# A change to a kernel

A Trainium2 kernel in raw Bass. Each change is traced through the code before it is run; then its result is given, and at the end why.

## The inputs

From the reference program:

~~~python
kernel_name = 'mk_prb_d2_jaxref_r8_f5b2c4'
~~~

The reference program's inputs, by name, type and shape:

~~~text
L0_attn_x: float32 [16, 256, 128]
L0_attn_Wq: float32 [128, 128]
L0_attn_Wk: float32 [128, 128]
L0_attn_Wv: float32 [128, 128]
L0_attn_Wo: float32 [128, 128]
L0_ffn_Wg: float32 [128, 8]
L0_ffn_bg: float32 [8]
L0_ffn_W1: float32 [8, 128, 512]
L0_ffn_b1: float32 [8, 512]
L0_ffn_W2: float32 [8, 512, 128]
L0_ffn_b2: float32 [8, 128]
L1_attn_w_qkv: float32 [128, 384]
L1_attn_w_proj: float32 [128, 128]
L1_attn_b_proj: float32 [128]
L1_ffn_W_r: float32 [128, 128]
L1_ffn_W_k: float32 [128, 128]
L1_ffn_W_v: float32 [128, 128]
L1_ffn_mu_r: float32 [128]
L1_ffn_mu_k: float32 [128]
~~~

## The kernel

This version passes the check below. Parts that the changes do not touch are left out, as marked.

~~~python
from contextlib import ExitStack
import numpy as np
import concourse.bass as bass
from concourse import mybir
P = 128
D = 128
H, DH = 16, 8
B, T = 16, 256
TOK = B * T
NT = TOK // P
GT = 4
NG = NT // GT
NE, HID, TOPK = 8, 512, 2
NC = HID // P
NS = TOK * TOPK // P + NE - 1
EPS_LN, EPS_DEN, EPS_GATE = 1e-5, 1e-6, 1e-8
BIG = 3.0e38
# ... lines 18 to 24 stand in the diff
    _at += _n
NCONST = _at
def constant_table():
    c = np.zeros((P, NCONST), np.float32)
    row, col = np.arange(P)[:, None], np.arange(P)[None, :]
    def put(name, a):
        lo, hi = CONSTS[name]
        c[:, lo:hi] = a
    put("ident", row == col)
# ... lines 34 to 40 stand in the diff
    ang = (np.arange(T, dtype=np.float32)[:, None] * inv[None, :].astype(np.float32)).astype(np.float32)
    cos, sin = np.cos(ang), np.sin(ang)
    cos = np.tile(np.concatenate([cos, cos], 1), (1, 2 * H))
    sin = np.tile(np.concatenate([sin, -sin], 1), (1, 2 * H))
    put("cos", cos.reshape(2, P, 2 * D).transpose(1, 0, 2).reshape(P, -1))
    put("sin", sin.reshape(2, P, 2 * D).transpose(1, 0, 2).reshape(P, -1))
    put("first", NE - np.arange(NE))
    put("tile_no", 1 + np.arange(NT))
    put("pair_no", 2 * row + np.arange(TOPK))
    put("slot_row", TOK * TOPK + 256 + row + P * np.arange(NS))
    return c
def build(nc, x_in, Wq, Wk, Wv, Wo, Wg, bg, W1, b1, W2, b2, w_qkv, w_proj, b_proj, W_r, W_k, W_v,
# ... lines 53 to 55 left out
    ds = bass.ds
    st = ExitStack()
    def sbuf(name, shape, dt=f32):
        return st.enter_context(nc.sbuf_tensor(name, shape, dt))
    def sem(name):
        return st.enter_context(nc.semaphore(name))
# ... lines 62 to 64 left out
    def const(name):
        lo, hi = CONSTS[name]
        return cst[:, lo:hi]
    ident = const("ident")
    x_sb = sbuf("x_sb", [P, NT, D])
    xn = [sbuf(f"xn{p}", [P, GT, D]) for p in range(2)]
# ... lines 71 to 76 left out
    wT = sbuf("wT", [P, 7, P])
    wg_sb = sbuf("wg_sb", [P, NE])
    wqkv2 = sbuf("wqkv2", [P, 3 * D])
    wproj = sbuf("wproj", [P, D])
    mu = sbuf("mu", [P, 2])
# ... lines 82 to 86 left out
    bias3 = sbuf("bias3", [3, NBIAS], bf16)
    ones_bf = sbuf("ones_bf", [P, P], bf16)
# ... lines 89 to 91 left out
    mv = [sbuf(f"mv{p}", [P, GT, 2]) for p in range(2)]
    ve = [sbuf(f"ve{p}", [P, GT]) for p in range(2)]
    rstd = [sbuf(f"rstd{p}", [P, GT]) for p in range(2)]
    mhalf = sbuf("mhalf", [P, GT])
    eps_ln = sbuf("eps_ln", [P, GT])
# ... lines 97 to 127 left out
    hid = [sbuf(f"hid{n}", [P, HID]) for n in range(2)]
    hidT = [sbuf(f"hidT{n}", [P, NC, P]) for n in range(2)]
    outer = [sbuf(f"outer{r}", [P, H * DH * DH])[:, :] for r in range(2)]
    cq = sbuf("cq", [P, H * DH * DH])[:, :]
    att = sbuf("att", [P, 5, D])
# ... lines 133 to 141 stand in the diff
    bias_in, bias_split, bias_rows = sem("bias_in"), sem("bias_split"), sem("bias_rows")
    small_ready, pool_const = sem("small_ready"), sem("pool_const")
    ln_stats, ln_mv, ve_ready, rstd_ready = sem("ln_stats"), sem("ln_mv"), sem("ve_ready"), sem("rstd_ready")
    xn_ready, xT_ps, xT_ready = sem("xn_ready"), sem("xT_ps"), sem("xT_ready")
    xn_saved = [sem("xn_saved0"), sem("xn_saved1")]
    lg_ps, lg_ready, qkv_ps, qkv_raw = sem("lg_ps"), sem("lg_ready"), sem("qkv_ps"), sem("qkv_raw")
    route, gate_in, gate_exp = sem("route"), sem("gate_in"), sem("gate_exp")
    rank_in, rank_ps = sem("rank_in"), sem("rank_ps")
    hot_half = sem("hot_half")
    hot_ready, tab_ps, exp_ready, idx_ready = sem("hot_ready"), sem("tab_ps"), sem("exp_ready"), sem("idx_ready")
    sine_ready, cosine_ready, rot_ready, phi_parts, phi_ready = (
        sem("sine_ready"), sem("cosine_ready"), sem("rot_ready"), sem("phi_parts"), sem("phi_ready"))
    xg_in = [sem(f"xg_in{n}") for n in range(NX)]
    xgT_ps, xgT_ready, up_ps, gelu_ready = sem("xgT_ps"), sem("xgT_ready"), sem("up_ps"), sem("gelu_ready")
    hT_ps, hT_ready, down_ps, ye_ready = sem("hT_ps"), sem("hT_ready"), sem("down_ps"), sem("ye_ready")
    ye_out = [sem(f"ye_out{n}") for n in range(NX)]
    outer_ready, cum_ps, cq_ready, num_ready, y_ready = (
        sem("outer_ready"), sem("cum_ps"), sem("cq_ready"), sem("num_ready"), sem("y_ready"))
    den_ready, rden_ready, yT_ps, yT_ready, o_ps, o_ready, x_attn = (
        sem("den_ready"), sem("rden_ready"), sem("yT_ps"), sem("yT_ready"), sem("o_ps"), sem("o_ready"), sem("x_attn"))
    ITS = NG // 2
    def after_first(it):
        return not (isinstance(it, int) and it == 0)
# ... lines 165 to 167 left out
    def stats1_vector(v, g, p):
        for k in range(GT):
            last = nc.vector.bn_stats(stats[p][:, k, :], x_sb[:, ds(g * GT + k, 1), :])
        last.then_inc(ln_stats, 1)
        wait_alone(v, ln_stats, g + 1)
        for k in range(GT):
            last = nc.vector.bn_aggr(mv[p][:, k, :], stats[p][:, k, :])
        last.then_inc(ln_mv, 1)
    def norm1_vector(v, g, p):
        v.wait_ge(rstd_ready, g + 1)
        if not (isinstance(g, int) and g < 2):
            v.wait_ge(xT_ps, g - 1)
            v.wait_ge(xn_saved[p], (g // 2) * 16)
        for k in range(GT):
            last = nc.vector.tensor_scalar(xn[p][:, k, :], x_sb[:, ds(g * GT + k, 1), :].rearrange("p a d -> p (a d)"),
                                           mv[p][:, k, 0:1], rstd[p][:, k:k + 1], ALU.subtract, ALU.mult)
        last.then_inc(xn_ready, 1)
    def rstd_pool(pool, g, p):
        pool.wait_ge(ln_mv, g + 1)
        nc.gpsimd.tensor_tensor(ve[p][:, :], mv[p][:, :, 1], eps_ln[:, :], ALU.add).then_inc(ve_ready, 1)
        pool.wait_ge(ve_ready, g + 1)
        nc.gpsimd.tensor_tensor(rstd[p][:, :], ve[p][:, :], mhalf[:, :], ALU.pow).then_inc(rstd_ready, 1)
    def xT_tensor(pe, g, p):
        pe.wait_ge(xn_ready, g + 1)
        if not (isinstance(g, int) and g < 2):
            pe.wait_ge(xT_ready, g - 1)
        for k in range(GT):
            last = nc.tensor.transpose(ps[p][:, k * P:(k + 1) * P], xn[p][:, k, :], ident)
        last.then_inc(xT_ps, 1)
    def project1_tensor(pe, g, p):
        pe.wait_ge(xT_ready, g + 1)
        if not (isinstance(g, int) and g < 2):
# ... lines 200 to 210 left out
    def xT_scalar(act, g, p):
# ... lines 212 to 214 left out
        nc.scalar.copy(xT[p][:, :, :].rearrange("p a b -> p (a b)"), ps[p]).then_inc(xT_ready, 1)
# ... lines 216 to 223 left out
    def ahead_by_one(eng, first, then, between=None):
# ... lines 225 to 248 left out
    def xg_transpose(pe, base, s, shared=None):
# ... lines 250 to 256 left out
        nc.tensor.transpose(ps[6][:, 0:P], xg[n][:, :], ident).then_inc(xgT_ps, 1)
# ... lines 258 to 286 left out
    def out_copy(act, base, s):
# ... lines 288 to 291 left out
        nc.scalar.copy(ye[n][:, :], ps[7][:, 0:D]).then_inc(ye_ready, 1)
    def xgT_copy(act, base, s):
# ... lines 294 to 297 left out
        nc.scalar.copy(xgT[p][:, :], ps[6][:, 0:P]).then_inc(xgT_ready, 1)
# ... lines 299 to 304 left out
    def hidT_copy(act, base, s):
# ... lines 306 to 309 left out
        nc.scalar.copy(hidT[p][:, :, :].rearrange("p a b -> p (a b)"), ps[5]).then_inc(hT_ready, 1)
    def expert_scalar(act, base, s, last=NS, between=None):
# ... lines 312 to 323 left out
    def sine(pool, b, p):
# ... lines 325 to 328 left out
        nc.gpsimd.tensor_tensor(rot_e[p][:, :].rearrange("p (t c) -> p t c", t=2), tiles_of(b),
                                const("sin").rearrange("p (t c) -> p t c", t=2), ALU.mult).then_inc(sine_ready, 1)
    def rotary(v, b, p):
        if not (isinstance(b, int) and b < 2):
            v.wait_ge(phi_ready, b - 1)
        nc.vector.tensor_tensor(rot[p][:, :].rearrange("p (t c) -> p t c", t=2), tiles_of(b),
                                const("cos").rearrange("p (t c) -> p t c", t=2), ALU.mult).then_inc(cosine_ready, 1)
# ... lines 336 to 342 left out
    def exp_relu(act, b, p):
        act.wait_ge(rot_ready, b + 1)
        nc.scalar.activation(rot_e[p][:, :], rot[p][:, :], ACT.Exp)
        nc.scalar.activation(rot[p][:, :], rot[p][:, :], ACT.Relu).then_inc(phi_parts, 1)
    def phi(v, b, p):
        v.wait_ge(phi_parts, b + 1)
        nc.vector.scalar_tensor_tensor(out=tiles_of(b), in0=rot_e[p][:, :].rearrange("p (t c) -> p t c", t=2), scalar=1.0,
                                       in1=rot[p][:, :].rearrange("p (t c) -> p t c", t=2),
                                       op0=ALU.min, op1=ALU.add).then_inc(phi_ready, 1)
    def attn_outer(v, b, r):
# ... lines 353 to 359 left out
        nc.vector.tensor_tensor(outer[r].rearrange("p (h d e) -> p h d e", d=DH, e=DH),
                                k.unsqueeze(3).broadcast_to([P, H, DH, DH]),
                                vv.unsqueeze(2).broadcast_to([P, H, DH, DH]), ALU.mult).then_inc(outer_ready, 1)
    def attn_cumsum(pe, b, r):
        i = b * 2 + r
        pe.wait_ge(outer_ready, i + 1)
        if not (isinstance(i, int) and i == 0):
            pe.wait_ge(cq_ready, i * 2)
        for half in range(2):
            cols = slice(half * 512, half * 512 + 512)
            nc.tensor.matmul(ps[half], const("tri_incl"), outer[r][:, cols], start=True, stop=(r == 0))
            if r:
                nc.tensor.matmul(ps[half], const("ones"), outer[0][:, cols], start=False, stop=True)
        last = nc.tensor.matmul(ps[2][:, 0:D], const("tri_incl"), qkv3[:, ds(i, 1), D:2 * D],
                                start=True, stop=(r == 0))
        if r:
            last = nc.tensor.matmul(ps[2][:, 0:D], const("ones"), qkv3[:, ds(i - 1, 1), D:2 * D],
                                    start=False, stop=True)
        last.then_inc(cum_ps, 1)
    def attn_apply(v, b, r):
        i = b * 2 + r
        q = qkv3[:, ds(i, 1), 0:D].rearrange("p a c -> p (a c)")
        v.wait_ge(cum_ps, i + 1)
        nc.vector.tensor_tensor(cqk, ps[2][:, 0:D], q, ALU.mult).then_inc(cq_ready, 1)
        for half in range(2):
            last = nc.vector.tensor_tensor(
                cq[:, half * 512:half * 512 + 512].rearrange("p (c e) -> p c e", e=DH),
                ps[half].rearrange("p (c e) -> p c e", e=DH),
                qkv3[:, ds(i, 1), half * 64:half * 64 + 64].rearrange("p a c -> p (a c)").unsqueeze(2).broadcast_to([P, 64, DH]),
                ALU.mult)
        last.then_inc(cq_ready, 1)
    def attn_divide(v, i):
        v.wait_ge(cq_ready, i * 2 + 1)
        nc.vector.tensor_reduce(den, cqk.rearrange("p (h d) -> p h d", d=DH), AX.X, ALU.add).then_inc(den_ready, 1)
# ... lines 394 to 396 left out
        nc.vector.reciprocal(rden, den).then_inc(rden_ready, 1)
        v.wait_ge(cq_ready, i * 2 + 2)
        nc.vector.tensor_reduce(num.rearrange("p (h e) -> p h e", e=DH),
                                cq.rearrange("p (h d e) -> p h e d", d=DH, e=DH), AX.X, ALU.add).then_inc(num_ready, 1)
        v.wait_ge(num_ready, i + 1)
        v.wait_ge(rden_ready, i + 1)
        if not (isinstance(i, int) and i == 0):
            v.wait_ge(yT_ps, i)
        nc.vector.tensor_tensor(y_tok.rearrange("p (h e) -> p h e", e=DH), num.rearrange("p (h e) -> p h e", e=DH),
                                rden.unsqueeze(2).broadcast_to([P, H, DH]), ALU.mult).then_inc(y_ready, 1)
    def attn_transpose(pe, i, j):
        pe.wait_ge(y_ready, i + 1)
        pe.wait_ge(xgT_ready, j)
        nc.tensor.transpose(ps[6][:, P:2 * P], y_tok, ident).then_inc(yT_ps, 1)
    def attn_project(pe, i, j):
        pe.wait_ge(yT_ready, i + 1)
        pe.wait_ge(ye_ready, j)
        nc.tensor.matmul(ps[7][:, 0:D], yT0, wT[:, 3, :], start=True, stop=True).then_inc(o_ps, 1)
    def attn_yT(act, i):
        act.wait_ge(yT_ps, i + 1)
        if not (isinstance(i, int) and i == 0):
            act.wait_ge(o_ps, i)
        nc.scalar.copy(yT0, ps[6][:, P:2 * P]).then_inc(yT_ready, 1)
    def attn_o(act, i):
        act.wait_ge(o_ps, i + 1)
        if not (isinstance(i, int) and i == 0):
            act.wait_ge(x_attn, i)
        nc.scalar.copy(o_tok, ps[7][:, 0:D]).then_inc(o_ready, 1)
    def attn_add(pool, i):
        pool.wait_ge(o_ready, i + 1)
        nc.gpsimd.tensor_tensor(x_sb[:, i, :], o_tok, x_sb[:, i, :], ALU.add).then_inc(x_attn, 1)
    at = [0]
    def view(n):
# ... lines 430 to 449 stand in the diff
        sem("x1_ready"), sem("ln2_stats"), sem("ln2_mv"), sem("ve2_ready"), sem("rstd2_ready"))
    x1_part = sem("x1_part")
    xn2_ready, xT2_ps, xT2_ready, mu_x, mixed = sem("xn2_ready"), sem("xT2_ps"), sem("xT2_ready"), sem("mu_x"), sem("mixed")
# ... lines 453 to 475 stand in the diff
                last = nc.vector.scalar_tensor_tensor(
                    out=xi, in0=ymoe[p][:, (n * TOPK + k) * D:(n * TOPK + k + 1) * D],
                    scalar=sel[k][:, ds(g * GT + n, 1)], in1=xi, op0=ALU.mult, op1=ALU.add)
            last.then_inc(x1_part if k == 0 else x1_ready, 1)
            wait_alone(v, x1_part if k == 0 else x1_ready, g + 1)
        for n in range(GT):
            last = nc.vector.bn_stats(stats[p][:, n, :], x_sb[:, ds(g * GT + n, 1), :])
        last.then_inc(ln2_stats, 1)
        wait_alone(v, ln2_stats, g + 1)
# ... lines 485 to 651 stand in the diff
    with nc.Block() as block:
        @block.sync
        def _(sp):
            for lo, n, s in ((0, 2 * GT, x_first), (2 * GT, NT - 2 * GT, x_rest)):
                sp.dma_start(x_sb[:, lo:lo + n, :],
                             x_in.rearrange("b t d -> (b t) d").rearrange("(n p) d -> p n d", p=P)[:, lo:lo + n, :]
                             ).then_inc(s, 16)
            def save(it):
                for p in range(2):
                    g = it * 2 + p
                    sp.wait_ge(xn_ready, g + 1)
                    sp.dma_start(xn_dram.rearrange("(n p) d -> p n d", p=P)[:, ds(g * GT, GT), :], xn[p][:, :, :]
                                 ).then_inc(xn_saved[p], 16)
            save(0)
            sp.dma_start(w1_sb[:, :, :], W1.rearrange("e f h -> f e h")).then_inc(late_in, 16)
            sp.dma_start(w2_sb[:, :, :], W2.rearrange("e (c p) f -> p (e c) f", p=P)).then_inc(late_in, 16)
            with sp.Fori(1, ITS) as it:
# ... lines 669 to 687 stand in the diff
            act.dma_start(cst[:, :], consts).then_inc(consts_in, 16)
            for n, w in enumerate((Wq, Wk, Wv, Wo, W_r, W_k, W_v)):
                act.dma_start(w_raw[:, n, :], w).then_inc(wts_in, 16)
            act.dma_start(wg_sb[:, :], Wg).then_inc(wts_in, 16)
            act.dma_start(bias_sp[:, 0:NE * HID // P], b1.rearrange("e h -> (e h)").rearrange("(p c) -> p c", p=P)).then_inc(bias_in, 16)
            act.dma_start(bias_sp[:, NE * HID // P:BIASP // P], b2.rearrange("e h -> (e h)").rearrange("(p c) -> p c", p=P)).then_inc(bias_in, 16)
            act.dma_start(bias_sp[:, BIASP // P:NBIAS // P], b_proj.rearrange("(p c) -> p c", p=P)).then_inc(bias_in, 16)
            act.dma_start(bg_sb[:, :], bg.rearrange("(a e) -> a e", a=1).broadcast_to([P, NE])).then_inc(bias_in, 16)
            act.dma_start(mu[:, 0:1], mu_r.rearrange("(p c) -> p c", p=P)).then_inc(bias_in, 16)
            act.dma_start(mu[:, 1:2], mu_k.rearrange("(p c) -> p c", p=P)).then_inc(bias_in, 16)
            act.dma_start(wqkv2[:, :], w_qkv).then_inc(late_in, 16)
# ... lines 699 to 705 stand in the diff
                for lo, hi in ((0, BIAS2), (BIAS2, BIASP), (BIASP, NBIAS)):
                    act.dma_start(bias3[n:n + 1, lo:hi].rearrange("a (p c) -> a p c", p=P),
                                  bias_part[:, n, lo // P:hi // P]).then_inc(bias_rows, 16)
            act.wait_ge(gate_in, 1)
            nc.scalar.activation(rt[3][:, :, :], rt[3][:, :, :], ACT.Exp).then_inc(gate_exp, 1)
# ... lines 711 to 713 left out
            def step(b, base, s, p):
                i = b * 2 + s // 2
                after = s % 2 == 1 and not (isinstance(i, int) and i == 0)
# ... lines 717 to 719 left out
                if s == 2 and not (isinstance(b, int) and b > B - 2):
# ... lines 721 to 724 left out
            with act.Fori(1, NFULL // 2 - 1) as bb:
# ... lines 726 to 730 left out
                    step(b, b * SPI, s, b % 2)
            j = NFULL * SPI
            expert_scalar(act, 0, j, between=lambda: attn_yT(act, NT - 1))
            attn_o(act, NT - 1)
# ... lines 735 to 748 stand in the diff
            nc.gpsimd.memset(eps_ln[:, :], EPS_LN).then_inc(pool_const, 1)
            pool.wait_ge(pool_const, 2)
            def rs(it):
                for p in range(2):
                    rstd_pool(pool, it * 2 + p, p)
            rs(0)
            with pool.Fori(1, ITS) as it:
# ... lines 756 to 760 left out
            for p in range(2):
                pool.wait_ge(xn_saved[p], 16 * ITS)
            for j in range(AHEAD):
                gather(pool, j)
            for j in range(NS):
                if j + AHEAD < NS:
                    gather(pool, j + AHEAD)
                scatter(pool, j)
                if j % SPI == SPI - 2 and j // SPI < NFULL:
                    if j // SPI + 2 < B:
# ... lines 771 to 781 stand in the diff
            pe.wait_ge(wts_in, 16 * 8)
            for n in range(7):
                last = nc.tensor.transpose(ps[4 + n // 4][:, (n % 4) * P:(n % 4 + 1) * P], w_raw[:, n, :], ident)
            last.then_inc(wT_ps, 1)
            pe.wait_ge(wT_ready, 2)
# ... lines 787 to 789 left out
            pe.wait_ge(lg_ready, NG)
            nc.tensor.matmul(ps[0][:, 0:NT * NE], tri_bf[:, :], m_bf[:, :, :].rearrange(flat), start=True, stop=False)
            nc.tensor.matmul(ps[0][:, 0:NT * NE], ones_bf[:, :], cex_bf[:, :, :].rearrange(flat), start=False, stop=True)
            nc.tensor.matmul(ps[1][:, 0:NE], ones_bf[:, :], cin_bf[:, :], start=True, stop=True).then_inc(rank_ps, 1)
# ... lines 794 to 803 left out
            with pe.Fori(1, ITS) as it:
# ... lines 805 to 811 left out
            def expert(reg, j):
                pe.reg_load(reg, slot_exp[0:1, ds(j, 1)])
# ... lines 814 to 825 left out
            def step(b, base, s):
                i = b * 2 + s // 2
                if s % 2 == 0:
                    o = i - 1 if not (isinstance(i, int) and i < 2) else None
                    expert_tensor(base, s, yT=o, o=o, between=lambda: attn_cumsum(pe, b, s // 2))
                elif isinstance(i, int) and i == 0:
# ... lines 832 to 839 left out
            with pe.Fori(1, NFULL) as b:
                for s in range(SPI):
                    step(b, b * SPI, s)
            j = NFULL * SPI
            expert_tensor(0, j, yT=NT - 1, o=NT - 1, between=lambda: attn_transpose(pe, NT - 1, j + 4))
            attn_project(pe, NT - 1, j + 1)
            expert_tensor(0, j + 1, yT=NT, o=NT)
# ... lines 847 to 860 stand in the diff
            v.wait_ge(consts_in, 16)
            nc.vector.tensor_copy(ones_bf[:, :], const("ones"))
            nc.vector.tensor_copy(tri_bf[:, :], const("tri_excl"))
            nc.vector.tensor_copy(iota_bf[:, :], const("iota")).then_inc(small_ready, 1)
# ... lines 865 to 867 left out
            TS(one_mu[:, :], mu[:, :], -1.0, 1.0, ALU.mult, ALU.add)
# ... lines 869 to 882 left out
            def per_tile(a):
                return a.unsqueeze(2).broadcast_to([P, NT, NE])
            def per_expert(a):
                return a.unsqueeze(1).broadcast_to([P, NT, NE])
            def row(n):
# ... lines 888 to 890 left out
            v.wait_ge(lg_ready, NG)
            done(TT(logits, lg[:, :, :], per_expert(bg_sb[:, :]), ALU.add))
            cur = logits
            for k in range(TOPK):
                done(RED(row(k), cur, AX.X, ALU.max))
                done(TT(A3[0], cur, per_tile(row(k)), ALU.is_equal))
                done(TT(A3[0], A3[0], per_expert(const("first")), ALU.mult))
                done(RED(row(2), A3[0], AX.X, ALU.max))
                done(TT(oh[k][:, :, :], per_expert(const("first")), per_tile(row(2)), ALU.is_equal))
                if k == 0:
                    TT(A3[3], logits, per_tile(row(0)), ALU.subtract).then_inc(gate_in, 1)
                    done(nc.vector.scalar_tensor_tensor(out=A3[1], in0=oh[0][:, :, :], scalar=-BIG, in1=logits,
                                                        op0=ALU.mult, op1=ALU.add))
                    cur = A3[1]
            done(TT(A3[0], oh[0][:, :, :], oh[1][:, :, :], ALU.add))
            nc.vector.tensor_copy(m_bf[:, :, :], A3[0])
            a, b_, sh = 0, 1, 1
            while sh < NT:
                nc.vector.tensor_copy(rt[b_][:, 0:sh, :], rt[a][:, 0:sh, :])
                done(TT(rt[b_][:, sh:, :], rt[a][:, sh:, :], rt[a][:, 0:NT - sh, :], ALU.add))
# ... lines 911 to 914 left out
            done(TS(e8[:, 0, :], ps[1][:, 0:NE], float(P - 1), None, ALU.add))
# ... lines 916 to 919 left out
            for sh in (1, 2, 4):
                nc.vector.tensor_copy(e8[:, b2_, 0:sh], e8[:, a_, 0:sh])
                done(TT(e8[:, b2_, sh:], e8[:, a_, sh:], e8[:, a_, 0:NE - sh], ALU.add))
# ... lines 923 to 936 left out
            def onehots(it):
                for p in range(2):
# ... lines 939 to 949 left out
                    for k in range(TOPK):
                        TT(hot_val[p][:, 0, k, :, :], hot_hi[p][:, k, :, :],
                           const("tile_no")[:, ds(g * GT, GT)].unsqueeze(2).broadcast_to([P, GT, NS]), ALU.mult)
                        last = TS(hot_val[p][:, 1, k, :, :], hot_hi[p][:, k, :, :], const("pair_no")[:, k:k + 1], None, ALU.mult)
                    last.then_inc(hot_ready, 1)
            onehots(0)
            with v.Fori(1, ITS) as it:
                onehots(it)
            done(TT(cmp8[:, :, :], const("iota")[:, 0:NS].unsqueeze(2).broadcast_to([P, NS, NE]),
                    ends.unsqueeze(1).broadcast_to([P, NS, NE]), ALU.is_ge))
            done(RED(tab[:, 0, :], cmp8[:, :, :], AX.X, ALU.add))
            done(TS(tab[:, 0, :], tab[:, 0, :], float(NE - 1), None, ALU.min))
            nc.vector.tensor_copy(slot_exp[:, :], tab[:, 0, :]).then_inc(exp_ready, 1)
            v.wait_ge(tab_ps, NG)
            done(TS(tab[:, 1, :], ps[2][:, 0:NS], float(2 * P), -float(2 * P), ALU.mult, ALU.add))
            TS(tab[:, 3, :], ps[2][:, 0:NS], 0.0, None, ALU.is_equal)
            done(TT(tab[:, 2, :], ps[2][:, NS:2 * NS], tab[:, 1, :], ALU.add))
            done(TT(tab[:, 3, :], tab[:, 3, :], const("slot_row"), ALU.mult))
            done(TT(tab[:, 3, :], tab[:, 3, :], tab[:, 2, :], ALU.add))
# ... lines 969 to 973 left out
            RED(row(5), A3[3], AX.X, ALU.add)
            TT(A3[1], A3[3], oh[0][:, :, :], ALU.mult)
            done(TT(A3[2], A3[3], oh[1][:, :, :], ALU.mult))
            RED(row(6), A3[1], AX.X, ALU.add)
            RED(row(7), A3[2], AX.X, ALU.add)
            done(nc.vector.reciprocal(row(8), row(5)))
            TT(row(6), row(6), row(8), ALU.mult)
            done(TT(row(7), row(7), row(8), ALU.mult))
            done(nc.vector.scalar_tensor_tensor(out=row(9), in0=row(6), scalar=EPS_GATE, in1=row(7), op0=ALU.add, op1=ALU.add))
            done(nc.vector.reciprocal(row(10), row(9)))
            TT(sel[0][:, :], row(6), row(10), ALU.mult)
            done(TT(sel[1][:, :], row(7), row(10), ALU.mult))
# ... lines 986 to 1005 left out
            with v.Fori(1, B // 2 - 1) as bb:
                for p in range(2):
                    batch(bb * 2 + p, p, 2)
            batch(B - 2, 0, 1)
            batch(B - 1, 1, 0)
# ... lines 1011 to 1031 stand in the diff
        'L1_ffn_W_k', 'L1_ffn_W_v', 'L1_ffn_mu_r', 'L1_ffn_mu_k']
def kernel(**inputs):
    import concourse.bacc as _bacc
    from concourse.bass_utils import run_bass_kernel_spmd as _run
    nc = _bacc.Bacc("TRN2", target_bir_lowering=False, num_devices=1)
    arrays, args = {}, []
    for name in _INS:
        a = np.ascontiguousarray(inputs[name])
# ... lines 1040 to 1043 left out
    out = nc.dram_tensor("out_0", (B, T, D), mybir.dt.float32, kind="ExternalOutput").ap()
# ... lines 1045 to 1047 left out
~~~

## The check

Each version is built for the chip and then run in the instruction-level simulator with its race detector on. The run must end, and the outputs must be finite and agree with the reference within bounds. A version can fail by a data race, a semaphore race, a deadlock, NaN or inf, wrong values, a read of memory that it has not written, or a refusal by the build. The simulator fills memory that was never written with NaN and refuses most reads of bytes that still belong to an earlier tile.

## Change 1, to the kernel above

~~~diff
--- before.py
+++ after.py
@@ -18,7 +18,7 @@
 BIAS2, BIASP, NBIAS = NE * HID, NE * HID + NE * D, NE * HID + NE * D + D
 CONSTS = {}
 _at = 0
-for _name, _n in (("ident", P), ("tri_incl", P), ("tri_excl", P), ("ones", P), ("head_block", P),
+for _name, _n in (("ident", P), ("tri_incl", P), ("tri_excl", P), ("ones", P), ("head_mask", P + H),
                   ("iota", P), ("cos", 2 * 2 * P), ("sin", 2 * 2 * P), ("first", NE), ("tile_no", NT),
                   ("pair_no", TOPK), ("slot_row", NS)):
     CONSTS[_name] = (_at, _at + _n)
@@ -34,7 +34,7 @@
     put("tri_incl", row <= col)
     put("tri_excl", row < col)
     put("ones", 1.0)
-    put("head_block", row // DH == col // DH)
+    put("head_mask", np.concatenate([row // DH == col // DH, row // DH == np.arange(H)[None, :]], 1))
     put("iota", col + 0 * row)
     half = DH // 2
     inv = np.float32(10000.0) ** (-np.arange(half, dtype=np.float32) / np.float32(half))
@@ -133,9 +133,8 @@
     cqk, num, y_tok, yT0, o_tok = (att[:, n, :] for n in range(5))
     dens = sbuf("dens", [P, 2, H])
     den, rden = dens[:, 0, :], dens[:, 1, :]
-    ps = [st.enter_context(nc.psum_tensor(f"bank{n}", [P, 512], f32)) for n in range(8)]
-    for n in range(8):
-        ps[n] = ps[n][:, :]
+    ps_all = st.enter_context(nc.psum_tensor("banks", [P, 8 * 512], f32))
+    ps = [ps_all[:, n * 512:(n + 1) * 512] for n in range(8)]
     consts_in, wts_in, late_in = sem("consts_in"), sem("wts_in"), sem("late_in")
     x_first, x_rest = sem("x_first"), sem("x_rest")
     wT_ps, wT_ready = sem("wT_ps"), sem("wT_ready")
@@ -430,20 +429,23 @@
         at[0] += n
         return qkv[:, at[0] - n:at[0]]
     GP = GT * P
+    DA = D + H
     ymoe = [view(GT * TOPK * D) for _ in range(2)]
     xT2 = [view(2 * (T + 1)) for _ in range(2)]
     mix_t = [[view(GP) for _ in range(2)] for _ in range(2)]
     e_q, r_q, phi_q = view(GP), view(GP), view(GP)
     e_k, r_k, phi_k = view(GP), view(GP), view(GP)
-    v_aug = view(GT * (D + 1))
-    kvm = view(2 * D)
-    skm = view(2 * D)
-    rcp = view(GP)
+    v_aug = view(GT * DA).rearrange("p (n c) -> p n c", c=DA)
+    kvm = view(2 * DA).rearrange("p (b c) -> p b c", c=DA)
+    rcp = view(GT * H).rearrange("p (n h) -> p n h", h=H)
+    y1 = view(GP)
     yT1 = view(GP)
-    e_r, sig = view(GP), view(GP)
-    k_act = view(GP)
+    tanh_r = view(GP)
+    k_relu, k_act = view(GP), view(GP)
     res = [outer[p][:, 0:GP] for p in range(2)]
     assert at[0] <= NT * 3 * D
+    kv_bank = ps_all[:, 2 * 512:4 * 512].rearrange("p (n c) -> p n c", c=2 * D)
+    nd_bank = ps_all[:, 6 * 512:8 * 512].rearrange("p (n c) -> p n c", c=256)
     g_exp = sem("g_exp")
     y_in = [sem("y_in0"), sem("y_in1")]
     x1_ready, ln2_stats, ln2_mv, ve2_ready, rstd2_ready = (
@@ -453,23 +455,27 @@
     q_ps, kv_ps, r_ps, kf_ps = sem("q_ps"), sem("kv_ps"), sem("r_ps"), sem("kf_ps")
     qparts, kparts, v_ready = sem("qparts"), sem("kparts"), sem("v_ready")
     phiq_ready, phik_ready, kact_ready = sem("phiq_ready"), sem("phik_ready"), sem("kact_ready")
-    KV_ps, KV_ready, nd_ps, rcp_ready, yT1_ready = sem("KV_ps"), sem("KV_ready"), sem("nd_ps"), sem("rcp_ready"), sem("yT1_ready")
-    er_ready, sig_parts, vf_ps, pr_ps = sem("er_ready"), sem("sig_parts"), sem("vf_ps"), sem("pr_ps")
-    out_parts, res_ready = sem("out_parts"), sem("res_ready")
+    relu_ready = sem("relu_ready")
+    KV_ps, KV_ready, nd_ps, rcp_ready, y1_ready = sem("KV_ps"), sem("KV_ready"), sem("nd_ps"), sem("rcp_ready"), sem("y1_ready")
+    yT1_ps, yT1_ready = sem("yT1_ps"), sem("yT1_ready")
+    tanh_ready, vf_ps, pr_ps = sem("tanh_ready"), sem("vf_ps"), sem("pr_ps")
+    ffn_ready, rest_ready, res_ready = sem("ffn_ready"), sem("rest_ready"), sem("res_ready")
     out_done = [sem("out_done0"), sem("out_done1")]
     pads = sem("pads")
-    def late(g):
-        return not isinstance(g, int)
-    def load_y(sp, it, p):
-        g = it * 2 + p
-        if late(it):
+    def from_(g, n):
+        return not isinstance(g, int) or g >= n
+    def till(g, n):
+        return not isinstance(g, int) or g <= n
+    def x1_of(g):
+        return x_sb[:, ds(g * GT, GT), :].rearrange("p a c -> p (a c)")
+    def load_y(sp, g, p):
+        if from_(g, 2):
             sp.wait_ge(x1_ready, g - 1)
         sp.dma_start(ymoe[p].rearrange("p (n c) -> p n c", n=GT),
                      y_dram[0:TOK * TOPK, :].rearrange("(n p k) d -> p n (k d)", p=P, k=TOPK)[:, ds(g * GT, GT), :]
                      ).then_inc(y_in[p], 16)
-    def front_vector(v, it, p):
-        g = it * 2 + p
-        v.wait_ge(y_in[p], (it + 1) * 16)
+    def combine(v, g, p):
+        v.wait_ge(y_in[p], (g // 2 + 1) * 16)
         for k in range(TOPK):
             for n in range(GT):
                 xi = x_sb[:, ds(g * GT + n, 1), :].rearrange("p a c -> p (a c)")
@@ -485,167 +491,234 @@
         for n in range(GT):
             last = nc.vector.bn_aggr(mv[p][:, n, :], stats[p][:, n, :])
         last.then_inc(ln2_mv, 1)
-    def norm2_vector(v, it, p):
-        g = it * 2 + p
+    def rstd2(pool, g, p):
+        pool.wait_ge(ln2_mv, g + 1)
+        nc.gpsimd.tensor_tensor(ve[p][:, :], mv[p][:, :, 1], eps_ln[:, :], ALU.add).then_inc(ve2_ready, 1)
+        pool.wait_ge(ve2_ready, g + 1)
+        nc.gpsimd.tensor_tensor(rstd[p][:, :], ve[p][:, :], mhalf[:, :], ALU.pow).then_inc(rstd2_ready, 1)
+    def norm2(v, g, p):
         v.wait_ge(rstd2_ready, g + 1)
-        if late(it):
+        if from_(g, 2):
             v.wait_ge(xT2_ps, g - 1)
         for n in range(GT):
             last = nc.vector.tensor_scalar(xn[p][:, n, :], x_sb[:, ds(g * GT + n, 1), :].rearrange("p a c -> p (a c)"),
                                            mv[p][:, n, 0:1], rstd[p][:, n:n + 1], ALU.subtract, ALU.mult)
         last.then_inc(xn2_ready, 1)
+    def xT2_transpose(pe, g, p):
+        pe.wait_ge(xn2_ready, g + 1)
+        if from_(g, 2):
+            pe.wait_ge(yT1_ready, g - 1)
+        elif g == 1:
+            pe.wait_ge(xT2_ready, 1)
+        for n in range(GT):
+            last = nc.tensor.transpose(ps[1][:, n * P:(n + 1) * P], xn[p][:, n, :], ident)
+        last.then_inc(xT2_ps, 1)
     def xT2_of(p):
         return xT2[p].rearrange("p (b t) -> p b t", t=T + 1)
-    def mix_vector(v, it, p):
-        g = it * 2 + p
+    def xT2_copy(act, g, p):
+        act.wait_ge(xT2_ps, g + 1)
+        if from_(g, 2):
+            act.wait_ge(q_ps, g - 1)
+            act.wait_ge(mixed, g - 1)
+        nc.scalar.copy(xT2_of(p)[:, :, 1:T + 1], ps[1].rearrange("p (b t) -> p b t", t=T)).then_inc(xT2_ready, 1)
+        act.wait_ge(xT2_ready, g + 1)
+        if from_(g, 2):
+            act.wait_ge(kf_ps, g - 1)
+        for m in range(2):
+            last = nc.scalar.activation(mix_t[p][m].rearrange("p (b t) -> p b t", t=T), xT2_of(p)[:, :, 1:T + 1],
+                                        ACT.Copy, scale=mu[:, m:m + 1])
+        last.then_inc(mu_x, 1)
+    def mix(v, g, p):
         v.wait_ge(mu_x, g + 1)
         for m in range(2):
             t = mix_t[p][m].rearrange("p (b t) -> p b t", t=T)
             last = nc.vector.scalar_tensor_tensor(out=t, in0=xT2_of(p)[:, :, 0:T], scalar=one_mu[:, m:m + 1],
                                                   in1=t, op0=ALU.mult, op1=ALU.add)
         last.then_inc(mixed, 1)
-    def back_vector(v, it, p):
-        g = it * 2 + p
+    def phi_k_vector(v, g):
         v.wait_ge(kparts, g + 1)
+        if from_(g, 1):
+            v.wait_ge(KV_ps, g)
         nc.vector.scalar_tensor_tensor(out=phi_k, in0=e_k, scalar=1.0, in1=r_k, op0=ALU.min, op1=ALU.add
                                        ).then_inc(phik_ready, 1)
+    def phi_q_vector(v, g):
         v.wait_ge(qparts, g + 1)
+        if from_(g, 1):
+            v.wait_ge(nd_ps, g)
         nc.vector.scalar_tensor_tensor(out=phi_q, in0=e_q, scalar=1.0, in1=r_q, op0=ALU.min, op1=ALU.add
                                        ).then_inc(phiq_ready, 1)
-        v.wait_ge(kf_ps, g + 1)
-        nc.vector.tensor_scalar(k_act, ps[5], 0.0, None, ALU.max).then_inc(kact_ready, 1)
-        v.wait_ge(kact_ready, g * 2 + 1)
-        nc.vector.tensor_tensor(k_act, k_act, k_act, ALU.mult).then_inc(kact_ready, 1)
-        v.wait_ge(er_ready, g + 1)
-        nc.vector.tensor_scalar(sig, e_r, 1.0, None, ALU.add).then_inc(sig_parts, 1)
+    def square_keys(v, g):
+        v.wait_ge(relu_ready, g + 1)
+        if from_(g, 1):
+            v.wait_ge(vf_ps, g)
+        nc.vector.tensor_tensor(k_act, k_relu, k_relu, ALU.mult).then_inc(kact_ready, 1)
+    def mask_KV(v, g):
         v.wait_ge(KV_ps, g + 1)
-        for b in range(2):
-            nc.vector.tensor_tensor(kvm[:, b * D:(b + 1) * D], ps[0][:, b * 256:b * 256 + D], const("head_block"), ALU.mult)
-            last = nc.vector.tensor_scalar(skm[:, b * D:(b + 1) * D], const("head_block"), ps[0][:, b * 256 + D:b * 256 + D + 1],
-                                           None, ALU.mult)
-        last.then_inc(KV_ready, 1)
-        v.wait_ge(sig_parts, g * 2 + 1)
-        nc.vector.reciprocal(sig, sig).then_inc(sig_parts, 1)
+        if from_(g, 1):
+            v.wait_ge(nd_ps, g)
+        nc.vector.tensor_tensor(kvm, ps[0].rearrange("p (b c) -> p b c", b=2)[:, :, 0:DA],
+                                const("head_mask").unsqueeze(1).broadcast_to([P, 2, DA]), ALU.mult
+                                ).then_inc(KV_ready, 1)
+    def divide(v, g):
         v.wait_ge(nd_ps, g + 1)
-        nc.vector.reciprocal(rcp, ps[6]).then_inc(rcp_ready, 1)
+        nc.vector.reciprocal(rcp, nd_bank[:, :, D:DA]).then_inc(rcp_ready, 1)
         v.wait_ge(rcp_ready, g + 1)
-        nc.vector.tensor_tensor(yT1, ps[1], rcp, ALU.mult).then_inc(yT1_ready, 1)
+        if from_(g, 1):
+            v.wait_ge(yT1_ps, g)
+        nc.vector.tensor_tensor(y1.rearrange("p (n h d) -> p n h d", h=H, d=DH),
+                                nd_bank[:, :, 0:D].rearrange("p n (h d) -> p n h d", d=DH),
+                                rcp.unsqueeze(3).broadcast_to([P, GT, H, DH]), ALU.mult).then_inc(y1_ready, 1)
+    def ffn(v, g, p):
         v.wait_ge(vf_ps, g + 1)
-        v.wait_ge(sig_parts, g * 2 + 2)
-        if late(it):
-            v.wait_ge(out_done[p], it * 16)
-        nc.vector.tensor_tensor(res[p], ps[2], sig, ALU.mult).then_inc(out_parts, 1)
-        v.wait_ge(out_parts, g * 2 + 1)
-        nc.vector.tensor_tensor(res[p], res[p], x_sb[:, ds(g * GT, GT), :].rearrange("p a c -> p (a c)"),
-                                ALU.add).then_inc(out_parts, 1)
-        v.wait_ge(out_parts, g * 2 + 2)
+        v.wait_ge(tanh_ready, g + 1)
+        if from_(g, 2):
+            v.wait_ge(out_done[p], g // 2 * 16)
+        nc.vector.scalar_tensor_tensor(out=res[p], in0=tanh_r, scalar=1.0, in1=ps[5], op0=ALU.add, op1=ALU.mult
+                                       ).then_inc(ffn_ready, 1)
+    def add_x1(pool, g, p):
+        pool.wait_ge(ffn_ready, g + 1)
+        nc.gpsimd.tensor_tensor(res[p], res[p], x1_of(g), ALU.add).then_inc(rest_ready, 1)
+    def finish(v, g, p):
+        v.wait_ge(rest_ready, g + 1)
         v.wait_ge(pr_ps, g + 1)
-        nc.vector.tensor_tensor(res[p], ps[3], res[p], ALU.add).then_inc(res_ready, 1)
-    def front_scalar(act, it, p):
-        g = it * 2 + p
-        act.wait_ge(xT2_ps, g + 1)
-        if late(it):
-            act.wait_ge(kv_ps, g - 1)
-            act.wait_ge(mixed, g - 1)
-        nc.scalar.copy(xT2_of(p)[:, :, 1:T + 1], ps[7].rearrange("p (b t) -> p b t", t=T)).then_inc(xT2_ready, 1)
-        act.wait_ge(xT2_ready, g + 1)
-        if late(it):
-            act.wait_ge(kf_ps, g - 1)
-        for m in range(2):
-            last = nc.scalar.activation(mix_t[p][m].rearrange("p (b t) -> p b t", t=T), xT2_of(p)[:, :, 1:T + 1],
-                                        ACT.Copy, scale=mu[:, m:m + 1])
-        last.then_inc(mu_x, 1)
-    def back_scalar(act, it, p):
-        g = it * 2 + p
-        notfirst = late(it) or p
+        nc.vector.tensor_tensor(res[p], ps[6], res[p], ALU.add).then_inc(res_ready, 1)
+    def k_scalar(act, g):
         act.wait_ge(kv_ps, g + 1)
-        if notfirst:
+        if from_(g, 1):
             act.wait_ge(phik_ready, g)
             act.wait_ge(KV_ps, g)
-        for hf in range(2):
-            kk = ps[2 + hf].rearrange("p (n c) -> p n c", c=2 * D)
-            nc.scalar.activation(e_k[:, hf * 256:hf * 256 + 256].rearrange("p (n c) -> p n c", c=D), kk[:, :, 0:D], ACT.Exp)
-            last = nc.scalar.activation(r_k[:, hf * 256:hf * 256 + 256].rearrange("p (n c) -> p n c", c=D), kk[:, :, 0:D], ACT.Relu)
-        last.then_inc(kparts, 1)
-        for hf in range(2):
-            kk = ps[2 + hf].rearrange("p (n c) -> p n c", c=2 * D)
-            last = nc.scalar.copy(v_aug.rearrange("p (n c) -> p n c", c=D + 1)[:, hf * 2:hf * 2 + 2, 0:D], kk[:, :, D:2 * D])
-        last.then_inc(v_ready, 1)
+        nc.scalar.activation(e_k.rearrange("p (n c) -> p n c", c=D), kv_bank[:, :, 0:D], ACT.Exp)
+        nc.scalar.activation(r_k.rearrange("p (n c) -> p n c", c=D), kv_bank[:, :, 0:D], ACT.Relu).then_inc(kparts, 1)
+        nc.scalar.copy(v_aug[:, :, 0:D], kv_bank[:, :, D:2 * D]).then_inc(v_ready, 1)
+    def q_scalar(act, g):
         act.wait_ge(q_ps, g + 1)
-        if notfirst:
+        if from_(g, 1):
             act.wait_ge(phiq_ready, g)
-        nc.scalar.activation(e_q, ps[1], ACT.Exp)
-        nc.scalar.activation(r_q, ps[1], ACT.Relu).then_inc(qparts, 1)
+        nc.scalar.activation(e_q, ps[7], ACT.Exp)
+        nc.scalar.activation(r_q, ps[7], ACT.Relu).then_inc(qparts, 1)
+    def yT1_copy(act, g):
+        act.wait_ge(yT1_ps, g + 1)
+        if from_(g, 1):
+            act.wait_ge(pr_ps, g)
+        nc.scalar.copy(yT1, ps[1]).then_inc(yT1_ready, 1)
+    def keys_scalar(act, g):
+        act.wait_ge(kf_ps, g + 1)
+        if from_(g, 1):
+            act.wait_ge(kact_ready, g)
+        nc.scalar.activation(k_relu, ps[5], ACT.Relu).then_inc(relu_ready, 1)
+    def gate_scalar(act, g):
         act.wait_ge(r_ps, g + 1)
-        if notfirst:
-            act.wait_ge(sig_parts, g * 2 - 1)
-        nc.scalar.activation(e_r, ps[4], ACT.Exp, scale=-1.0).then_inc(er_ready, 1)
-    def front_tensor(pe, it, p):
-        g = it * 2 + p
-        pe.wait_ge(xn2_ready, g + 1)
-        if late(it) or p:
-            pe.wait_ge(xT2_ready, g)
+        if from_(g, 1):
+            act.wait_ge(ffn_ready, g)
+        nc.scalar.activation(tanh_r, ps[4], ACT.Tanh, scale=0.5).then_inc(tanh_ready, 1)
+    def qkv_tensor(pe, g, p):
+        pe.wait_ge(xT2_ready, g + 1)
+        if from_(g, 1):
+            pe.wait_ge(v_ready, g)
         for n in range(GT):
-            last = nc.tensor.transpose(ps[7][:, n * P:(n + 1) * P], xn[p][:, n, :], ident)
-        last.then_inc(xT2_ps, 1)
-    def back_tensor(pe, it, p):
-        g = it * 2 + p
-        notfirst = late(it) or p
-        pe.wait_ge(xT2_ready, g + 1)
-        if notfirst:
-            pe.wait_ge(res_ready, g)
-        for n in range(GT):
-            last = nc.tensor.matmul(ps[2 + n // 2][:, (n % 2) * 256:(n % 2) * 256 + 256],
-                                    xT2_of(p)[:, n // 2, 1 + (n % 2) * P:1 + (n % 2) * P + P],
+            last = nc.tensor.matmul(kv_bank[:, n, :], xT2_of(p)[:, n // 2, 1 + (n % 2) * P:1 + (n % 2) * P + P],
                                     wqkv2[:, D:3 * D], start=True, stop=True)
         last.then_inc(kv_ps, 1)
-        if notfirst:
-            pe.wait_ge(yT1_ready, g)
-        nc.tensor.matmul(ps[1], wqkv2[:, 0:D], xT2_of(p)[:, :, 1:T + 1], start=True, stop=True).then_inc(q_ps, 1)
+        if from_(g, 1):
+            pe.wait_ge(y1_ready, g)
+        nc.tensor.matmul(ps[7], wqkv2[:, 0:D], xT2_of(p)[:, :, 1:T + 1], start=True, stop=True).then_inc(q_ps, 1)
+    def y1_transpose(pe, g):
+        pe.wait_ge(y1_ready, g + 1)
+        for n in range(GT):
+            last = nc.tensor.transpose(ps[1][:, n * P:(n + 1) * P], y1[:, n * P:(n + 1) * P], ident)
+        last.then_inc(yT1_ps, 1)
+    def rk_tensor(pe, g, p):
         pe.wait_ge(mixed, g + 1)
-        if notfirst:
-            pe.wait_ge(er_ready, g)
+        if from_(g, 1):
+            pe.wait_ge(tanh_ready, g)
         for n in range(GT):
             last = nc.tensor.matmul(ps[4][:, n * P:(n + 1) * P], mix_t[p][0][:, n * P:(n + 1) * P], wT[:, 4, :],
                                     start=True, stop=True)
         last.then_inc(r_ps, 1)
-        if notfirst:
-            pe.wait_ge(kact_ready, g * 2 - 1)
+        if from_(g, 1):
+            pe.wait_ge(ffn_ready, g)
         nc.tensor.matmul(ps[5], wT[:, 5, :], mix_t[p][1], start=True, stop=True).then_inc(kf_ps, 1)
+    def project2_tensor(pe, g):
+        pe.wait_ge(yT1_ready, g + 1)
+        for n in range(GT):
+            o = ps[6][:, n * P:(n + 1) * P]
+            nc.tensor.matmul(o, yT1[:, n * P:(n + 1) * P], wproj[:, :], start=True, stop=False)
+            last = nc.tensor.matmul(o, ones_bf[0:3, :], bias3[:, BIASP:BIASP + D], start=False, stop=True)
+        last.then_inc(pr_ps, 1)
+    def KV_tensor(pe, g):
         pe.wait_ge(phik_ready, g + 1)
         pe.wait_ge(v_ready, g + 1)
-        if notfirst:
+        if from_(g, 1):
             pe.wait_ge(KV_ready, g)
         for b in range(2):
             for r in range(2):
                 n = 2 * b + r
-                last = nc.tensor.matmul(ps[0][:, b * 256:b * 256 + D + 1], phi_k[:, n * D:(n + 1) * D],
-                                        v_aug[:, n * (D + 1):(n + 1) * (D + 1)], start=(r == 0), stop=(r == 1))
+                last = nc.tensor.matmul(ps[0][:, b * 256:b * 256 + DA], phi_k[:, n * D:(n + 1) * D],
+                                        v_aug[:, n, :], start=(r == 0), stop=(r == 1))
         last.then_inc(KV_ps, 1)
-        pe.wait_ge(kact_ready, g * 2 + 2)
+    def values_tensor(pe, g):
+        pe.wait_ge(kact_ready, g + 1)
         for n in range(GT):
-            last = nc.tensor.matmul(ps[2][:, n * P:(n + 1) * P], k_act[:, n * P:(n + 1) * P], wT[:, 6, :],
+            last = nc.tensor.matmul(ps[5][:, n * P:(n + 1) * P], k_act[:, n * P:(n + 1) * P], wT[:, 6, :],
                                     start=True, stop=True)
         last.then_inc(vf_ps, 1)
+    def nd_tensor(pe, g):
         pe.wait_ge(KV_ready, g + 1)
         pe.wait_ge(phiq_ready, g + 1)
-        for b in range(2):
-            cols = slice(b * T, b * T + T)
-            nc.tensor.matmul(ps[1][:, cols], kvm[:, b * D:(b + 1) * D], phi_q[:, cols], start=True, stop=True)
-            last = nc.tensor.matmul(ps[6][:, cols], skm[:, b * D:(b + 1) * D], phi_q[:, cols], start=True, stop=True)
+        if from_(g, 1):
+            pe.wait_ge(res_ready, g)
+        for n in range(GT):
+            last = nc.tensor.matmul(nd_bank[:, n, 0:DA], phi_q[:, n * P:(n + 1) * P], kvm[:, n // 2, :],
+                                    start=True, stop=True)
         last.then_inc(nd_ps, 1)
-        pe.wait_ge(yT1_ready, g + 1)
-        for n in range(GT):
-            o = ps[3][:, n * P:(n + 1) * P]
-            nc.tensor.matmul(o, yT1[:, n * P:(n + 1) * P], wproj[:, :], start=True, stop=False)
-            last = nc.tensor.matmul(o, ones_bf[0:3, :], bias3[:, BIASP:BIASP + D], start=False, stop=True)
-        last.then_inc(pr_ps, 1)
-    def rstd2(pool, it, p):
-        g = it * 2 + p
-        pool.wait_ge(ln2_mv, g + 1)
-        nc.gpsimd.tensor_tensor(ve[p][:, :], mv[p][:, :, 1], eps_ln[:, :], ALU.add).then_inc(ve2_ready, 1)
-        pool.wait_ge(ve2_ready, g + 1)
-        nc.gpsimd.tensor_tensor(rstd[p][:, :], ve[p][:, :], mhalf[:, :], ALU.pow).then_inc(rstd2_ready, 1)
+    def group_tensor(pe, g, p):
+        qkv_tensor(pe, g, p)
+        if from_(g, 1):
+            y1_transpose(pe, g - 1)
+        rk_tensor(pe, g, p)
+        if till(g, NG - 2):
+            xT2_transpose(pe, g + 1, 1 - p)
+        if from_(g, 1):
+            project2_tensor(pe, g - 1)
+        KV_tensor(pe, g)
+        values_tensor(pe, g)
+        nd_tensor(pe, g)
+    def group_vector(v, g, p):
+        if till(g, NG - 2):
+            norm2(v, g + 1, 1 - p)
+        if till(g, NG - 3):
+            combine(v, g + 2, p)
+        phi_k_vector(v, g)
+        square_keys(v, g)
+        phi_q_vector(v, g)
+        if from_(g, 1):
+            finish(v, g - 1, 1 - p)
+        mask_KV(v, g)
+        if till(g, NG - 2):
+            mix(v, g + 1, 1 - p)
+        ffn(v, g, p)
+        divide(v, g)
+    def group_scalar(act, g, p):
+        k_scalar(act, g)
+        if from_(g, 1):
+            yT1_copy(act, g - 1)
+        q_scalar(act, g)
+        keys_scalar(act, g)
+        gate_scalar(act, g)
+        if till(g, NG - 2):
+            xT2_copy(act, g + 1, 1 - p)
+    def group_pool(pool, g, p):
+        if till(g, NG - 3):
+            rstd2(pool, g + 2, p)
+        add_x1(pool, g, p)
+    def groups(eng, group):
+        for g in range(2):
+            group(eng, g, g)
+        with eng.Fori(1, ITS - 1) as it:
+            for p in range(2):
+                group(eng, it * 2 + p, p)
+        for g in range(NG - 2, NG):
+            group(eng, g, g % 2)
     NFULL = NT // 2
     SPI = 4
     TAIL = NS - NFULL * SPI
@@ -669,19 +742,20 @@
                 save(it)
             for n in range(NX):
                 sp.wait_ge(ye_out[n], 16 * len(range(n, NS, NX)))
-            load_y(sp, 0, 0)
-            load_y(sp, 0, 1)
-            def save_out(it, p):
-                g = it * 2 + p
+            for g in range(3):
+                load_y(sp, g, g % 2)
+            def save_out(g, p):
                 sp.wait_ge(res_ready, g + 1)
                 sp.dma_start(out.rearrange("b t d -> (b t) d").rearrange("(n p) d -> p n d", p=P)[:, ds(g * GT, GT), :],
                              res[p].rearrange("p (n d) -> p n d", n=GT)).then_inc(out_done[p], 16)
-            with sp.Fori(1, ITS) as it:
+            with sp.Fori(0, ITS - 2) as it:
                 for p in range(2):
-                    load_y(sp, it, p)
-                    save_out(it - 1, p)
+                    load_y(sp, it * 2 + (3 + p), 1 - p)
+                    save_out(it * 2 + p, p)
+            load_y(sp, NG - 1, 1)
+            for g in range(NG - 4, NG):
+                save_out(g, g % 2)
             for p in range(2):
-                save_out(ITS - 1, p)
                 sp.wait_ge(out_done[p], 16 * ITS)
         @block.scalar
         def _(act):
@@ -699,7 +773,8 @@
             act.dma_start(wproj[:, :], w_proj).then_inc(late_in, 16)
             act.wait_ge(wT_ps, 1)
             nc.scalar.copy(wT[:, 0:4, :].rearrange("p a b -> p (a b)"), ps[4]).then_inc(wT_ready, 1)
-            nc.scalar.copy(wT[:, 4:7, :].rearrange("p a b -> p (a b)"), ps[5][:, 0:3 * P]).then_inc(wT_ready, 1)
+            nc.scalar.copy(wT[:, 4:6, :].rearrange("p a b -> p (a b)"), ps[5][:, 0:2 * P])
+            nc.scalar.activation(wT[:, 6, :], ps[5][:, 2 * P:3 * P], ACT.Copy, scale=0.5).then_inc(wT_ready, 1)
             ahead_by_one(act, xT_scalar, project1_scalar)
             act.wait_ge(bias_split, 5)
             for n in range(3):
@@ -735,14 +810,8 @@
             for j in range(j + 1, NS):
                 expert_scalar(act, 0, j)
             act.wait_ge(pads, 3)
-            front_scalar(act, 0, 0)
-            front_scalar(act, 0, 1)
-            back_scalar(act, 0, 0)
-            back_scalar(act, 0, 1)
-            with act.Fori(1, ITS) as it:
-                for p in range(2):
-                    front_scalar(act, it, p)
-                    back_scalar(act, it, p)
+            xT2_copy(act, 0, 0)
+            groups(act, group_scalar)
         @block.gpsimd
         def _(pool):
             nc.gpsimd.memset(mhalf[:, :], -0.5).then_inc(pool_const, 1)
@@ -771,11 +840,9 @@
                         sine(pool, j // SPI + 2, j // SPI % 2)
                 if j % 2 and j // 2 - 1 in range(NT):
                     attn_add(pool, j // 2 - 1)
-            for p in range(2):
-                rstd2(pool, 0, p)
-            with pool.Fori(1, ITS) as it:
-                for p in range(2):
-                    rstd2(pool, it, p)
+            for g in range(2):
+                rstd2(pool, g, g)
+            groups(pool, group_pool)
         @block.tensor
         def _(pe):
             pe.wait_ge(consts_in, 16)
@@ -847,14 +914,10 @@
             for j in range(j + 2, NS):
                 expert_tensor(0, j)
             pe.wait_ge(pads, 3)
-            front_tensor(pe, 0, 0)
-            front_tensor(pe, 0, 1)
-            back_tensor(pe, 0, 0)
-            back_tensor(pe, 0, 1)
-            with pe.Fori(1, ITS) as it:
-                for p in range(2):
-                    front_tensor(pe, it, p)
-                    back_tensor(pe, it, p)
+            xT2_transpose(pe, 0, 0)
+            groups(pe, group_tensor)
+            y1_transpose(pe, NG - 1)
+            project2_tensor(pe, NG - 1)
         @block.vector
         def _(v):
             TT, TS, RED = nc.vector.tensor_tensor, nc.vector.tensor_scalar, nc.vector.tensor_reduce
@@ -1011,21 +1074,13 @@
             v.wait_ge(x_attn, NT)
             for p in range(2):
                 nc.vector.memset(xT2_of(p)[:, :, 0:1], 0.0).then_inc(pads, 1)
-            nc.vector.memset(v_aug.rearrange("p (n c) -> p n c", c=D + 1)[:, :, D:D + 1], 1.0).then_inc(pads, 1)
-            for p in range(2):
-                front_vector(v, 0, p)
-            for p in range(2):
-                norm2_vector(v, 0, p)
-            for p in range(2):
-                mix_vector(v, 0, p)
-            for p in range(2):
-                back_vector(v, 0, p)
-            with v.Fori(1, ITS) as it:
-                for p in range(2):
-                    front_vector(v, it, p)
-                    norm2_vector(v, it, p)
-                    mix_vector(v, it, p)
-                    back_vector(v, it, p)
+            nc.vector.memset(v_aug[:, :, D:DA], 1.0).then_inc(pads, 1)
+            combine(v, 0, 0)
+            norm2(v, 0, 0)
+            combine(v, 1, 1)
+            mix(v, 0, 0)
+            groups(v, group_vector)
+            finish(v, NG - 1, 1)
     return st
 _INS = ['L0_attn_x', 'L0_attn_Wq', 'L0_attn_Wk', 'L0_attn_Wv', 'L0_attn_Wo', 'L0_ffn_Wg', 'L0_ffn_bg', 'L0_ffn_W1',
         'L0_ffn_b1', 'L0_ffn_W2', 'L0_ffn_b2', 'L1_attn_w_qkv', 'L1_attn_w_proj', 'L1_attn_b_proj', 'L1_ffn_W_r',
~~~

### Trace

1. The diff, hunk by hunk.
- CONSTS: `head_block` (128 columns) becomes `head_mask` (P + H = 144), and `put` is changed to match.
- PSUM: eight bank tensors become one `ps_all`, with `ps[n]` as slices.
- Views: `v_aug`, `kvm`, `rcp`, `y1`, `tanh_r` and `k_relu` are new or reshaped. `kv_bank` covers banks 2-3, `nd_bank` banks 6-7.
- Semaphores: `relu_ready`, `y1_ready`, `yT1_ps`, `tanh_ready`, `ffn_ready` and `rest_ready` are new. `er_ready`, `sig_parts` and `out_parts` go.
- Stage functions: front/back are split into small functions, regrouped by `group_tensor`, `group_vector`, `group_scalar`, `group_pool` and driven by `groups`.
- sync: loads run three groups ahead, and saves are rescheduled.
- scalar: `wT[:, 6]` is scaled by 0.5, and the tail is `xT2_copy` plus `groups`.
- gpsimd, tensor, vector: new prologues and epilogues.

2. Constants. TOK = 4096, NT = 32, NG = 8, ITS = 4. `groups` runs g = 0, 1, then `Fori(1, ITS - 1)` with it = 1, 2 giving g = 2..5, then g = 6, 7. Each group runs once.

3. Do the views fit? ymoe 2048, xT2 1028, mix_t 2048, six GP views 3072, v_aug 4*144 = 576, kvm 288, rcp 64, y1 512, yT1 512, tanh_r 512, k_relu and k_act 1024. The sum is 11684, and the assert allows 32*384 = 12288. It holds.

4. Arithmetic of the gate. sigmoid(r) = 0.5(1 + tanh(r/2)). `scale=0.5` on Tanh, `scalar=1.0` with add then mult, and the 0.5 on `wT[:, 6, :]` give the same product. In `nd_tensor`, the output `nd_bank[:, n, 0:DA]` is tokens by 144: 128 numerators, then 16 head denominators, since v_aug's last 16 columns are 1.0 and the mask keeps `row // DH == h`. `divide` broadcasts `rcp` over DH. The formula agrees.

5. Banks 6 and 7. `qkv_tensor(g)` writes `ps[7]` after `pe.wait_ge(y1_ready, g)`, so divide(g-1) has read it. `nd_tensor(g)` waits `phiq_ready, g + 1`, behind the ACT reads of bank 7, and `res_ready, g`, behind finish(g-1)'s read of `ps[6]`. `project2_tensor(g-1)` writes bank 6 after `yT1_ready`, which lies behind `y1_ready`. Each access is ordered. VectorE reads banks 6 and 7 in one instruction; the Trainium skill's advanced details say trn2 allows reading several PSUM banks with one instruction.

6. Bank 1. `y1_transpose(g-1)` in group g comes after `pe.wait_ge(xT2_ready, g + 1)` in qkv_tensor, so xT2_copy(g) has read the bank. `xT2_transpose(g+1)` waits `yT1_ready` at g, so yT1_copy(g-1) has read it. For g+1 = 1, `elif g == 1` waits `xT2_ready, 1`. These orders hold within the loop.

7. Banks 2, 3, 4, 5, 0. `v_ready, g` guards 2-3, and it is attached to the last of three ACT readers on a strict FIFO engine. `tanh_ready, g` guards 4. Bank 5 goes kf matmul, Relu, `kact_ready, g + 1`, value matmul, ffn, then `ffn_ready, g` before the next kf matmul. `KV_ready, g` guards 0. No open pair here.

8. Does the steady loop form a cycle? Vector group g: norm2(g+1) needs `rstd2_ready` g+2, from the pool prologue or group g-1. combine(g+2) needs load_y(g+2). finish(g-1) needs `pr_ps` g, from project2(g-1) in PE group g, ahead of KV. nd(g) needs `res_ready` g, given by that finish. mix(g+1) needs xT2_copy(g+1), last in ACT group g, behind gate(g), which needs `ffn_ready` g from the preceding group. Middle trip g = 3: project2(2) waits yT1_ready 3, and ACT group 3 performs yT1_copy(2), the third increment. It advances.

9. sync. load_y 0, 1, 2; then load 3, save 0, load 4, save 1, load 5, save 2, load 6, save 3; load 7; saves 4 to 7. Load 7 stands behind save 3, which needs finish(3) in vector group 4; combine(7) is in group 5. ffn(2) needs `out_done[0]` 16 from save 0, fed by finish(0) in group 1. No cycle in these trips.

10. The last trip and the epilogues. Stages that lag by one need a trailing call for g = 7. PE has `y1_transpose(pe, NG - 1)` and `project2_tensor(pe, NG - 1)`. Vector has `finish(v, NG - 1, 1)`. Is there a trailing `yT1_copy` on ACT? `group_scalar` calls `yT1_copy(act, g - 1)` only under `from_(g, 1)`, so for copies 0..6. After `groups(act, group_scalar)` the next printed line is `@block.gpsimd`; the hunk leaves no gap there.

11. Count `yT1_ready`. Its only increment is `nc.scalar.copy(yT1, ps[1]).then_inc(yT1_ready, 1)` in `yT1_copy`, whose only call is that in group_scalar. Increments: g = 1 gives 1, ..., g = 7 gives 7. The final value is 7.

12. The waiter: `project2_tensor(pe, 7)` runs `pe.wait_ge(yT1_ready, g + 1)`, which is 8. It is never met. `pr_ps` then stays at 7. `finish(v, 7, 1)` waits `pr_ps` 8 for ever, `res_ready` stays at 7, and sync's `save_out(7, 1)` waits 8. PE, vector and sync all stand; ACT has run to its end. Could another reader of `ps[1]` write `yT1`? The old `yT1` write in back_vector is removed, and `divide` now writes `y1`. Nothing closes this.

13. Operand rules. k_act's matmul inputs are SBUF; GpSimd's `add_x1` takes `res` and `x_sb`, both SBUF; ffn has one PSUM input and mask_KV one. No refusal shows in these lines.

14. Weighing. The printed steady-state accesses are ordered, the sizes fit and the values agree. The missing eighth yT1 copy holds on every schedule, as seven increments can never meet a wait for eight. The forecast is a hang in the last group's projection.

Verdict before the run: it deadlocks (chance of passing: 3 in 100).

### Result

The version deadlocked.

~~~text
DeadlockException: Deadlock detected!
simulate(): machine quiescent with 30 timeline(s) still parked — deadlock:
  The program has branches, so an instruction said to be still to come may never run.
  Core 0: PE is stuck at I-3572 (Matmult, kernel.py:645): yT1_ready (Sem199) is 7 and must be >= 8. Everything found on this core that adds to it has run; ACT I-1009 (TensorCopy,
~~~

## Trying a fix

Steps 10 to 12 found this fault. The Matmult I-3572 at kernel.py:645, on which PE is stuck, is `project2_tensor(pe, NG - 1)`; the 7 and the 8 are step 11's total and step 12's wait on `yT1_ready`. The part on ACT I-1009 is cut. ACT owes the trailing copy.

~~~diff
--- before.py
+++ after.py
@@ -813,4 +813,5 @@
             xT2_copy(act, 0, 0)
             groups(act, group_scalar)
+            yT1_copy(act, NG - 1)
         @block.gpsimd
         def _(pool):
~~~

The added call waits `yT1_ps` 8, given by the trailing transpose, and `pr_ps` 7, given in PE group 7. It raises `yT1_ready` to 8, so the projection, the last `finish` and save 7 can follow. The other lagging and leading stages count eight calls each. Bank 1 and `yT1` stay ordered by these same waits. The remaining risk is a value or race fault in the tail that the deadlock kept from showing. Chance of passing: 89 in 100.

The patched version passed the check.

The run confirms that the eighth copy lets the program end with outputs that agree with the reference; the patched version was not run on a chip. It cures the fault: PE's last projection gets both its count and its data. The two waits inside `yT1_copy` order only that copy, so no overlap and no part of the change is given up. The code shows no other lagging stage without its trailing call.

## Why change 1 failed

The rule comes from the code's own counts: a wait is met only if enough increments exist, so a stage that runs one group behind owes one call after the loop on each engine that takes part in it. Before the change this stage did not lag: `back_vector` wrote `yT1` and `back_tensor` projected it in the same group, so each wait had its increment.

A chip would hang too, since no instruction raises the semaphore further; the Trainium skill's page on debugging hangs names unsatisfiable semaphore waits as a cause.

The trace in hindsight. The forecast of the trace was right. Steps 10 to 12 decided it, and they hold. The recounts hold: the views total 11684 of 12288, the groups run 0 to 7, and load 7 follows save 3. The failing run settles the doubt about another increment of `yT1_ready`. Because the patched version passed with one added line, the check also found no fault in the orders of banks and loads in steps 5 to 9, though that settles nothing about a chip. No deciding step rested on left-out lines.

To carry over. When a loop is software-pipelined so that some stages run one group behind, list every lagging stage on every engine and check that each has its trailing call after the loop. Compare the total increments of each semaphore with the largest value that any engine waits for.
